# A change to a kernel

A Trainium2 kernel in raw Bass. Each change is traced through the code before it is run; then its result is given, and at the end why.

## The inputs

The reference program's inputs, by name, type and shape:

~~~text
x: float32 [4, 512, 512]
ctx_2048: float32 [4, 64, 512]
mask_BxS2_ik0: int32 [4, 64]
g_xattn: float32 [1]
g_ffn: float32 [1]
L0_xattn_Wq: float32 [512, 512]
L0_xattn_bq: float32 [512]
L0_xattn_Wk: float32 [512, 512]
L0_xattn_bk: float32 [512]
L0_xattn_Wv: float32 [512, 512]
L0_xattn_bv: float32 [512]
L0_xattn_Wo: float32 [512, 512]
L0_xattn_bo: float32 [512]
L0_xattn_ln_gamma: float32 [512]
L0_xattn_ln_beta: float32 [512]
L0_xattn_residual_scale: float32 []
L0_ffn_gate_weight: float32 [8, 512]
L0_ffn_gate_up_proj: float32 [8, 2048, 512]
L0_ffn_down_proj: float32 [8, 512, 1024]
~~~

## The kernel

This version passes the check below. Parts that the changes do not touch are left out, as marked.

~~~python
import concourse.bass as bass
from concourse import mybir
from contextlib import ExitStack
ALU = mybir.AluOpType
ACT = mybir.ActivationFunctionType
AX = mybir.AxisListType
F32 = mybir.dt.float32
F32R = mybir.dt.float32r
I32 = mybir.dt.int32
F16 = mybir.dt.float16
P = 128
H = 512
KC = H // P
NB = 4
S = 512
TT = S // P
# ... lines 17 to 23 left out
I = 1024
TOPK = 2
GU = 4
DH = 2
PW = 4 * 512
# ... lines 29 to 32 left out
EPS = 1e-5
# ... lines 34 to 36 left out
HW = H + E
# ... lines 38 to 40 left out
def flamingo_gated_block(nc, x, ctx_t, consts, w_attn, b_rows, w_exp, out):
    st = ExitStack()
    with st:
        def sb(name, shape, dt=F32, scope=st):
            return scope.enter_context(nc.sbuf_tensor(name, shape, dt))
        def sem(name):
            return st.enter_context(nc.semaphore(name))
        bank = [st.enter_context(nc.psum_tensor(f"bank{i}", [P, 512], F32)) for i in range(8)]
        h_dram = nc.dram_tensor("h_rows", [TOK + P, HW], F32).ap()
        h_rows = h_dram.rearrange("(n p) d -> n p d", p=P)[:, :, 0:H]
        h_cw = h_dram.rearrange("(n p) d -> p n d", p=P)[:, 0:NT, H:HW]
        pad_cw = h_dram.rearrange("(n p) d -> n p d", p=P)[NT][:, H:HW]
# ... lines 53 to 61 left out
        tg = sb("tg", [P, 3])
# ... lines 63 to 78 left out
        pa = ExitStack()
# ... lines 80 to 85 left out
        wv_hi, wv_lo = (sb(n, [P, KC, H], F32R, vws) for n in ("wv_hi", "wv_lo"))
        vws.close()
        dh = sb("dh", [P, TT, H], F32, pa)
        xr = sb("xr", [P, TT, H], F32, pa)
        wq_hi, wq_lo = (sb(n, [P, KC, H], F32R, pa) for n in ("wq_hi", "wq_lo"))
# ... lines 91 to 93 left out
        wo_hi, wo_lo = (sb(n, [P, KC, H], F32R, pa) for n in ("wo_hi", "wo_lo"))
        kvw = ExitStack()
        wk_hi, wk_lo = (sb(n, [P, KC, H], F32R, kvw) for n in ("wk_hi", "wk_lo"))
# ... lines 97 to 108 left out
        v_all = sb("v_all", [P, NB + 1, H], F32, pa)
# ... lines 110 to 115 left out
        bo_two = sb("bo_two", [P, H], F32R, pa)
# ... lines 117 to 121 left out
        xs = sb("xs", [P, TT, H], F32, pa)
        hs = sb("hs", [P, TT, H], F32, pa)
        rows = sb("rows", [P, 4, H], F32, pa)
# ... lines 125 to 129 left out
        mn_a = sb("mn_a", [P, TT], F32, pa)
        nm_a = sb("nm_a", [P, TT], F32, pa)
        st6 = sb("st6", [P, TT, 6], F32, pa)
        mv = sb("mv", [P, TT, 2], F32, pa)
# ... lines 134 to 139 stand in the diff
        nmh = sb("nmh", [P, TT], F32, pa)
        mhalf = sb("mhalf", [P, TT], F32, pa)
        pa.close()
        pe_ = ExitStack()
        raw = sb("raw", [P, GU + DH, PW], F32, pe_)
        g_hi = sb("g_hi", [P, GU, KC, 512], F32R, pe_)
        g_lo = sb("g_lo", [P, GU, KC, 512], F32R, pe_)
        dn_hi = sb("dn_hi", [P, DH, 4, H], F32R, pe_)
        dn_lo = sb("dn_lo", [P, DH, 4, H], F32R, pe_)
# ... lines 149 to 155 left out
        y_sb = sb("y_sb", [P, H], F32, pe_)
# ... lines 157 to 193 left out
        def f32(ap):
            return ap.bitcast(F32)
        wload = [sem(f"attn_weights{w}_loaded") for w in range(4)]
        cload, xload, rload, crload, setup = (sem(n) for n in
            ("constants_loaded", "x_loaded", "residual_loaded", "context_loaded", "pool_setup"))
        gates_ready, w_hi_done, w_lo_done = sem("gates_ready"), sem("attn_w_hi"), sem("attn_w_lo")
        dset, row_load = sem("vector_setup"), sem("bias_rows_loaded")
        wk_load = [sem(f"key_weight_chunk{k}_loaded") for k in range(1, KC)]
        wk_h, wk_l = sem("key_weight_hi"), sem("key_weight_lo")
        wv_load = [sem(f"value_weight_chunk{k}_loaded") for k in range(1, KC)]
        wv_h, wv_l = sem("value_weight_hi"), sem("value_weight_lo")
        ln_bias, ln_stats, ln_mean, ln_var, ln_rstd, hs_done = (sem(n) for n in
            ("ln_bias", "ln_stats", "ln_mean", "ln_var", "ln_rstd", "hs_done"))
        xt_tr, xt_h, xt_l = sem("xt_transposed"), sem("xt_hi_done"), sem("xt_lo_done")
        c_h, c_l, kv_mm, kv_sb, k_h, k_l, v_h, v_l = (sem(n) for n in
            ("context_hi", "context_lo", "kv_product", "kv_biased", "k_hi_placed", "k_lo_placed",
             "v_hi_placed", "v_lo_placed"))
        q_mm, q_h, q_l = sem("q_product"), sem("q_hi_done"), sem("q_lo_done")
        s_mm, s_clip, s_exp, e_h, e_l = (sem(n) for n in
            ("scores_product", "scores_clipped", "exp_done", "exp_hi_done", "exp_lo_done"))
        pair_mm, o_ev, den_c, den_r, r_h, r_l, r_mm, o_nd, o_h, o_l = (sem(n) for n in
            ("pair_product", "context_copied", "sums_copied", "sums_inverted", "inverse_hi", "inverse_lo",
             "inverse_spread", "context_normalised", "o_hi_done", "o_lo_done"))
        o_l2, last_xb = sem("o_lo_second_half_done"), sem("last_x_with_beta")
        d_mm, dstats, dmean, dvar, drstd, dgam, xb_done, x1_done = (sem(n) for n in
            ("delta_product", "delta_stats", "delta_mean", "delta_var", "delta_rstd",
             "delta_gamma", "x_with_beta", "x1_done"))
# ... lines 221 to 226 stand in the diff
        pad_store = sem("pad_rows_stored")
        gate_ones, gate_mm, gate_centred = (sem(n) for n in ("gate_mean_selector", "gate_mean_product", "gate_centred"))
        entry, entry_tok, entry_act, gap_done = (sem(n) for n in
            ("slot_entries_placed", "slot_entries_token", "slot_entries_by_act", "slot_entries_distance"))
        rt, rt_pool, rt_act, rt_pe = (sem(n) for n in ("routing_vector", "routing_pool", "routing_act", "routing_product"))
        slots, cw_ready, cw_store = sem("slots_ready"), sem("combine_weights_ready"), sem("combine_weights_stored")
        w_next, w_moved = sem("slot_weights_taken"), sem("slot_weights_moved")
        tables = sem("tables_ready")
        raw_in = [sem(f"raw_piece{p}_loaded") for p in range(GU + DH)]
        gu_hi, gu_split, dn_h, dn_split = (sem(n) for n in ("gu_hi_done", "gu_split_done", "down_hi_done", "down_split_done"))
        idx_g, idx_s, gath, scat = (sem(n) for n in ("gather_index", "scatter_index", "rows_gathered", "rows_scattered"))
        gt_tr, gt_h, gt_l = sem("slot_rows_transposed"), sem("slot_rows_hi"), sem("slot_rows_lo")
        gu_mm, silu_done, hid_done, hd_tr, hd_h, hd_l = (sem(n) for n in
            ("gate_up_product", "silu_done", "hidden_done", "hidden_transposed", "hidden_hi", "hidden_lo"))
        y_mm, y_ready, y_free = sem("down_product"), sem("y_ready"), sem("y_added")
        block = st.enter_context(nc.Block())
        def product3(eng, psum, a_hi, a_lo, b_hi, b_lo, n=KC, first=True, last=True):
            for k in range(n):
                for j, (a, b) in enumerate(((a_hi, b_hi), (a_hi, b_lo), (a_lo, b_hi))):
                    mm = eng.matmul(psum, a(k), b(k), start=(first and k == 0 and j == 0),
                                    stop=(last and k == n - 1 and j == 2))
            return mm
        k_bank = (bank[0], bank[1], bank[6], bank[7])
        LAST = NB - 1
        tail_bank = (bank[4], bank[5], bank[6], bank[7])
# ... lines 252 to 258 left out
        def plain(eng):
            eng.wait_ge(wload[0], 16)
        @block.sync
        def _(sp):
            sp.dma_start(c_raw[:, :, :], ctx_t).then_inc(crload, 16)
            for k in range(KC):
                sp.dma_start(raw[:, 0, k * H:(k + 1) * H], w_attn[0][:, k * H:(k + 1) * H]).then_inc(
                    wk_load[k - 1] if k else wload[0], 16)
            for k in range(KC):
                sp.dma_start(raw[:, 1, k * H:(k + 1) * H], w_attn[1][:, k * H:(k + 1) * H]).then_inc(
                    wv_load[k - 1] if k else wload[1], 16)
            sp.dma_start(xs[:, :, :], x_b[0]).then_inc(xload, 16)
            sp.dma_start(raw[:, 2, :], w_attn[2]).then_inc(wload[2], 16)
            sp.dma_start(rows[:, :, :], b_rows.partition_broadcast(P)).then_inc(row_load, 16)
            sp.dma_start(raw[:, 3, :], w_attn[3]).then_inc(wload[3], 16)
            for t in range(TT):
                sp.sem_inc(x1_store[t], 16)
                sp.sem_inc(h_store[t], 16)
            def stores(n):
                for t in range(TT):
# ... lines 279 to 281 left out
                    sp.dma_start(h_rows[n * TT + t], dh[:, t, :]).then_inc(h_store[t], 16)
# ... lines 283 to 301 left out
            for p in range(2):
                sp.dma_start(raw[:, p, :], w_exp[0, p]).then_inc(raw_in[p], 16)
            sp.wait_ge(d_mm, NT)
            for p in range(2, GU):
                sp.dma_start(raw[:, p, :], w_exp[0, p]).then_inc(raw_in[p], 16)
# ... lines 307 to 309 left out
            for t in range(TT):
                sp.wait_ge(x1_store[t], 16 * (NB + 1))
                sp.wait_ge(h_store[t], 16 * (NB + 1))
            sp.wait_ge(lg_done, TT + NT)
            for p in range(GU, GU + DH):
                sp.dma_start(raw[:, p, :], w_exp[0, p]).then_inc(raw_in[p], 16)
            sp.wait_ge(gath, 16)
            with sp.Fori(1, E) as e:
                for p in range(GU):
                    sp.wait_ge(gu_split, (e - 1) * GU + p + 1)
                    sp.dma_start(raw[:, p, :], w_exp[e, p]).then_inc(raw_in[p], 16)
                for p in range(DH):
                    sp.wait_ge(dn_split, (e - 1) * DH + p + 1)
                    sp.dma_start(raw[:, GU + p, :], w_exp[e, GU + p]).then_inc(raw_in[GU + p], 16)
        @block.vector
        def _(dve):
            dve.sem_inc(hd_l, 2)
            dve.sem_inc(lg_done, TT)
            dve.wait_ge(crload, 16)
            dve.wait_ge(c_h, 1)
            dve.tensor_tensor(c_lo[:, :, :], c_raw[:, :, :], f32(c_hi[:, :, :]), ALU.subtract).then_inc(c_l, 1)
# ... lines 331 to 341 stand in the diff
                        dve.wait_ge(xload, (n + 1) * 16)
                    bn = dve.bn_stats(st_a[:, t, :], xs[:, t, :])
                if TT - 1 not in tiles:
                    return
# ... lines 346 to 348 left out
                for t in range(TT):
                    bn = dve.bn_aggr(mv_a[:, t, :], st_a[:, t, :])
                bn.then_inc(ln_mean, 1)
                dve.wait_ge(ln_mean, n + 1)
                dve.tensor_scalar(mn_a[:, :], mv_a[:, :, 0], -1.0, None, ALU.mult)
                dve.tensor_scalar(ve_a[:, :], mv_a[:, :, 1], EPS, None, ALU.add).then_inc(ln_var, 1)
            def x_low(n, k, first=False):
                dve.wait_ge(xt_h, n * KC + k + 1)
                dve.tensor_tensor(xt_lo[:, k, :], (k_bank[k] if first else bank[k % 2])[:, :], f32(xt_hi[:, k, :]),
                                  ALU.subtract).then_inc(xt_l, 1)
            def q_low(n, m):
                dve.wait_ge(q_h, n * KC + m + 1)
                dve.scalar_tensor_tensor(out=q_lo[:, m, :], in0=bank[2 + m % 2][:, :], scalar=bcol[:, 0, m:m + 1],
                                         in1=f32(q_hi[:, m, :]), op0=ALU.add, op1=ALU.subtract).then_inc(q_l, 1)
            def k_low(n):
                for g in range(4):
# ... lines 365 to 367 left out
                    dve.tensor_tensor(kbd_lo[r, :, c], k_all[r, :, bass.ds(n * T, T)], f32(kbd_hi[r, :, c]),
                                      ALU.subtract).then_inc(k_l, 1)
            def v_low(n):
                for i in range(4):
# ... lines 372 to 374 left out
                    dve.tensor_tensor(vbd_lo[r, :, q, 2 * q + g, :], v_heads(n, q, g),
                                      f32(vbd_hi[r, :, q, 2 * q + g, :]), ALU.subtract).then_inc(v_l, 1)
            def invert_sums(n):
# ... lines 378 to 381 left out
                dve.tensor_scalar(r_two[0:LO_ROW + NH, :], rden[:, :], 1.0, None, ALU.mult).then_inc(r_h, 1)
                dve.wait_ge(r_h, n + 1)
                dve.tensor_tensor(r_two[2 * LO_ROW:3 * LO_ROW + NH, :], rden[:, :], f32(r_two[0:LO_ROW + NH, :]),
                                  ALU.subtract).then_inc(r_l, 1)
            def normalise(n, m):
# ... lines 387 to 393 stand in the diff
                    dve.wait_ge(drstd, n * TT + r + 1)
                    if last:
                        dve.wait_ge(last_xb, r + 1)
                        dve.wait_ge(x1_store[r], 16 * NB)
                        dve.wait_ge(h_tr, (n - 1) * TT + r + 1)
                    else:
                        dve.wait_ge(xb_done, n * TT + r + 1)
                    dve.scalar_tensor_tensor(out=xr[:, r, :], in0=dh[:, r, :], scalar=rs[:, r:r + 1],
                                             in1=(xs if last else xr)[:, r, :],
                                             op0=ALU.mult, op1=ALU.add).then_inc(x1_done, 1)
                    dve.wait_ge(x1_done, n * TT + r + 1)
# ... lines 405 to 410 stand in the diff
                    dve.wait_ge(hstats, n * TT + r + 1)
                    dve.bn_aggr(mvh[:, r, :], st6h[:, r, :]).then_inc(hmean, 1)
# ... lines 413 to 419 stand in the diff
                    dve.wait_ge(dmean, n * TT + u + 1)
                    dve.tensor_scalar(ve[:, u:u + 1], mv[:, u, 1:2], EPS, None, ALU.add).then_inc(dvar, 1)
                    dve.wait_ge(h_store[u], (n + 1) * 16)
                    dve.scalar_tensor_tensor(out=dh[:, u, :], in0=delta[:, :], scalar=mv[:, u, 0:1],
                                             in1=rows[:, 2, :], op0=ALU.subtract, op1=ALU.mult).then_inc(dgam, 1)
            def keep_logits(n, t):
                dve.wait_ge(lg_mm, n * TT + t + 1)
                dve.wait_ge(hrstd, n * TT + t + 1)
                dve.tensor_scalar(logits[:, bass.ds(n * TT + t, 1), :].rearrange("p a e -> p (a e)"),
                                  h_bank(t, True)[:, 0:E], rsh[:, t:t + 1], None, ALU.mult).then_inc(lg_done, 1)
            def clip(b, s, first=False):
                dve.wait_ge(s_mm, b * PAIRS + s + 1)
                if not first:
                    dve.wait_ge(s_exp, b * PAIRS + s - 1)
                dve.tensor_scalar(sc[:, s % 2, :], bank[4 + s % 2][:, :], lim[:, bass.ds(b, 1)], -CLIP,
# ... lines 435 to 441 stand in the diff
                dve.wait_ge(setup, 22)
                dve.tensor_scalar(bo_two[0:1, :], rows[0:1, 1, :], 1.0, None, ALU.mult).then_inc(bo_done, 1)
                dve.tensor_scalar(bo_two[LO_ROW:LO_ROW + 1, :], rows[LO_ROW:LO_ROW + 1, 1, :], 1.0, None,
                                  ALU.mult).then_inc(bo_done, 1)
                dve.wait_ge(bo_done, 2)
                dve.tensor_tensor(bo_two[LO_ROW:LO_ROW + 1, :], rows[LO_ROW:LO_ROW + 1, 1, :],
                                  f32(bo_two[LO_ROW:LO_ROW + 1, :]), ALU.subtract).then_inc(bo_done, 1)
            v_bank = {3: bank[5], 0: bank[4], 1: bank[3], 2: bank[0]}
            def v_bias(i, places):
                dve.wait_ge(kv_mm, i + 2)
                for place in places:
                    dve.tensor_tensor(v_all[:, place, :], v_bank[V_ORDER[i]][:, :], rows[:, 0, :],
                                      ALU.add).then_inc(kv_sb, 1)
            def batch(b, back):
                if back:
# ... lines 457 to 462 left out
                    update_and_residual(b - 1, 0, None)
                    clip(b, 6)
                    clip(b, 7)
                    update_and_residual(b - 1, 1, 0)
                    x_low(b + 1, 0)
                    x_low(b + 1, 1)
                    update_and_residual(b - 1, 2, 1)
# ... lines 470 to 485 left out
                if back:
                    update_and_residual(b - 1, 3, 2)
                    update_and_residual(b - 1, None, 3)
# ... lines 489 to 503 left out
            for k in range(KC):
                dve.wait_ge(wk_h, k + 1)
                dve.tensor_tensor(wk_lo[:, k, :], raw[:, 0, k * H:(k + 1) * H], f32(wk_hi[:, k, :]),
                                  ALU.subtract).then_inc(wk_l, 1)
            for k in range(KC):
                dve.wait_ge(wv_h, k + 1)
                dve.tensor_tensor(wv_lo[:, k, :], raw[:, 1, k * H:(k + 1) * H], f32(wv_hi[:, k, :]),
                                  ALU.subtract).then_inc(wv_l, 1)
# ... lines 512 to 514 left out
            for m in range(KC):
                kb = dve.tensor_scalar(k_all[:, m, :], k_bank[m][:, 0:NB * T], bcol[:, 1, m:m + 1], None, ALU.add)
                if m % 2 == 1:
                    kb.then_inc(kv_sb, 1)
            dve.tensor_scalar(tg[:, 2:3], gsc[:, 2:3], 0.0, 0.3, ALU.max, ALU.min).then_inc(dset, 1)
            dve.tensor_scalar(lim[:, :], mask_sb[:, :], 0.5, 2.0 * CLIP, ALU.is_gt, ALU.mult).then_inc(dset, 1)
# ... lines 521 to 525 left out
            dve.tensor_tensor(gate_w, gate_w, bank[2][:, 0:E].unsqueeze(1).to_broadcast([P, KC, E]),
                              ALU.subtract).then_inc(gate_centred, 1)
            for k in range(KC):
                x_low(0, k, True)
            v_bias(1, (1,))
            k_low(0)
            q_low(0, 0)
            dve.wait_ge(dset, 2)
# ... lines 534 to 539 stand in the diff
            q_low(0, 2)
            def normalise_half(half, m):
                cols = slice(half * (S // 2), (half + 1) * (S // 2))
                if half == 0:
                    dve.wait_ge(r_mm, LAST * KC + m + 1)
                    dve.wait_ge(o_ev, NT)
                dve.tensor_tensor(o_un[:, m, cols], tail_bank[m][:, cols], o_un[:, m, cols], ALU.mult).then_inc(o_nd, 1)
            def first_half_low(m):
                dve.wait_ge(o_h, LAST * KC + m + 1)
                dve.tensor_tensor(o_lo[:, m, 0:S // 2], o_un[:, m, 0:S // 2], f32(o_hi[:, m, 0:S // 2]),
                                  ALU.subtract).then_inc(o_l, 1)
# ... lines 551 to 558 left out
            update_and_residual(LAST - 1, 0, None)
            update_and_residual(LAST - 1, 1, 0)
            invert_sums(LAST)
            normalise_half(0, 0)
            for m in range(1, KC):
                normalise_half(0, m)
                first_half_low(m - 1)
# ... lines 566 to 576 stand in the diff
                dve.tensor_tensor(dst.rearrange("p k n -> p (k n)"), raw[:, p, :],
                                  f32(hi.rearrange("p k n -> p (k n)")), ALU.subtract).then_inc(done, 1)
            def first_gu(p):
                dve.wait_ge(gu_hi, p + 1)
# ... lines 581 to 592 left out
            def choose(c, lg, m):
                link(dve.tensor_reduce(m[:, :, 0], lg, AX.X, ALU.max))
                link(dve.tensor_tensor(eq[:, :, :], lg, bc(m[:, :, :]), ALU.is_equal))
                link(dve.scalar_tensor_tensor(out=tmp3[:, :, :], in0=eq[:, :, :], scalar=-float(E),
                                              in1=iota_e[:, :, :], op0=ALU.mult, op1=ALU.add))
# ... lines 598 to 600 left out
            link(dve.scalar_tensor_tensor(out=lg2[:, :, :], in0=oh[:, 0, :, :], scalar=NEG_BIG,
                                          in1=logits[:, :, :], op0=ALU.mult, op1=ALU.add))
            choose(1, lg2[:, :, :], m2)
            link(dve.tensor_tensor(wk[:, 1, :], m2[:, :, 0], m1[:, :, 0], ALU.subtract))
            diff_step[0] = step[0]
            dve.memset(sel[:, NT, :], 0.0)
            link(dve.tensor_tensor(sel[:, 0:NT, :], oh[:, 0, :, :], oh[:, 1, :, :], ALU.add))
            sel_step[0] = step[0]
            dve.wait_ge(rt_act, 1)
            link(dve.tensor_scalar(wden[:, :], wk[:, 1, :], 1.0, None, ALU.add))
            link(dve.reciprocal(wk[:, 0, :], wden[:, :]))
            link(dve.tensor_scalar(wk[:, 0, :], wk[:, 0, :], tg[:, 1:2], None, ALU.mult))
            link(dve.tensor_tensor(wk[:, 1, :], wk[:, 1, :], wk[:, 0, :], ALU.mult))
# ... lines 614 to 618 left out
            link(dve.tensor_reduce(tl[:, :, 0], cmp_n[:, :, :], AX.X, ALU.add))
            link(dve.tensor_tensor(trm[:, :, :], tri[:, :, :],
                                   tl[:, :, 0].unsqueeze(1).to_broadcast([P, E, E]), ALU.mult))
            link(dve.tensor_reduce(tend[:, :, 0], trm[:, :, :], AX.X, ALU.add))
            link(dve.tensor_tensor(base[:, :], tend[:, :, 0], tl[:, :, 0], ALU.subtract))
            link(dve.scalar_tensor_tensor(out=slot_no[:, :, :], in0=base[:, :].unsqueeze(1).to_broadcast(NE3), scalar=float(P),
                                          in1=bank[0][:, 0:NT * E].rearrange("p (t e) -> p t e", e=E),
                                          op0=ALU.mult, op1=ALU.add))
            link(dve.tensor_tensor(prod[:, :, :, :], oh[:, :, :, :], slot_no[:, :, :].unsqueeze(1).to_broadcast(NE4),
                                   ALU.mult))
            link(dve.tensor_reduce(rank[:, :, :], prod[:, :, :, :], AX.X, ALU.add))
# ... lines 630 to 642 left out
            link(dve.tensor_tensor(tok_tile[:, 0, :, :], tok_tile[:, 0, :, :],
                                   tok1[:, :].unsqueeze(2).to_broadcast(by_tile), ALU.mult))
# ... lines 645 to 649 left out
            link(dve.tensor_scalar(tz[:, :], bank[2][:, 0:SLOTT], 0.0, pidx[:, 0:1], ALU.is_equal, ALU.mult))
            link(dve.scalar_tensor_tensor(out=slot_idx[:, :], in0=bank[2][:, 0:SLOTT], scalar=-1.0, in1=tz[:, :],
                                          op0=ALU.add, op1=ALU.add))
# ... lines 653 to 655 left out
            link(dve.tensor_reduce(tabf[:, :, 0], ind[:, 0:E - 1, :].rearrange("p e n -> p n e"), AX.X, ALU.add))
            link(dve.memset(tabf[:, :, 1:4], 0.0))
            link(dve.tensor_tensor(tabf[:, 0:SLOTT - 1, 1], tabf[:, 1:SLOTT, 0], tabf[:, 0:SLOTT - 1, 0], ALU.subtract))
# ... lines 659 to 665 left out
            dve.tensor_tensor(gt_lo[:, :, :].rearrange("p k n -> p (k n)"), bank[6][:, :],
                              f32(gt_hi[:, :, :].rearrange("p k n -> p (k n)")), ALU.subtract).then_inc(gt_l, 1)
# ... lines 668 to 671 left out
            with dve.Fori(0, used) as g:
                expert = dve.value_load(tile_tab[0:1, bass.ds(g, 1), 0:1].rearrange("p a b -> p (a b)"), min_val=0, max_val=E - 1)
                last = dve.value_load(tile_tab[0:1, bass.ds(g, 1), 1:2].rearrange("p a b -> p (a b)"), min_val=0, max_val=1)
                first = dve.value_load(tile_tab[0:1, bass.ds(g, 1), 2:3].rearrange("p a b -> p (a b)"), min_val=0, max_val=1)
                def hidden_lo(p):
                    dve.wait_ge(hd_h, g * GU + p + 1)
                    dve.tensor_tensor(hd_lo[:, 2 * p:2 * p + 2, :].rearrange("p k n -> p (k n)"),
                                      bank[4 + p % 2][:, 0:256],
                                      f32(hd_hi[:, 2 * p:2 * p + 2, :].rearrange("p k n -> p (k n)")),
                                      ALU.subtract).then_inc(hd_l, 1)
# ... lines 682 to 689 left out
                for p in range(GU):
                    dve.wait_ge(silu_done, g * GU + p + 1)
                    dve.tensor_tensor(hid[:, p, :], silu[:, p, :], bank[p][:, 256:512], ALU.mult).then_inc(hid_done, 1)
# ... lines 693 to 703 left out
                dve.tensor_tensor(gt_lo[:, :, :].rearrange("p k n -> p (k n)"), bank[6][:, :],
                                  f32(gt_hi[:, :, :].rearrange("p k n -> p (k n)")), ALU.subtract).then_inc(gt_l, 1)
# ... lines 706 to 709 left out
        def _(pool):
# ... lines 711 to 715 left out
            pool.memset(ht[:, 0, 0, :], 1.0 / H).then_inc(gate_ones, 1)
# ... lines 717 to 733 left out
            def ln_inverse(n):
# ... lines 735 to 737 left out
                pool.tensor_tensor(nm_a[:, :], mn_a[:, :], rs_a[:, :], ALU.mult).then_inc(ln_bias, 1)
            def o_low(n, m):
                pool.wait_ge(o_h, n * KC + m + 1)
                pool.tensor_tensor(o_lo[:, m, :], o_un[:, m, :], f32(o_hi[:, m, :]), ALU.subtract).then_inc(o_l, 1)
            def add_beta(n, t):
                pool.wait_ge(rload, (n + 1) * 16)
                pool.tensor_tensor(xr[:, t, :], xr[:, t, :], rows[:, 3, :], ALU.add).then_inc(xb_done, 1)
            def inverse_delta(n, t):
                pool.wait_ge(dvar, n * TT + t + 1)
                pool.tensor_tensor(rs[:, t:t + 1], ve[:, t:t + 1], mhalf[:, 0:1], ALU.pow).then_inc(drstd, 1)
            def inverse_h(n, t):
# ... lines 749 to 752 left out
                pool.tensor_scalar(nmh[:, t:t + 1], mvh[:, t, 0:1], rsh[:, t:t + 1], -1.0,
                                   ALU.mult, ALU.mult).then_inc(hbias, 1)
            def ex_low(b, s):
                pool.wait_ge(e_h, b * PAIRS + s + 1)
                pool.tensor_tensor(ex_lo[:, s % RING, :], ex[:, s % 2, :], f32(ex_hi[:, s % RING, :]),
                                   ALU.subtract).then_inc(e_l, 1)
            def batch(b, back):
                if back:
# ... lines 761 to 766 left out
                    inverse_delta(b - 1, 0)
                    add_beta(b - 1, 1)
                    add_beta(b - 1, 2)
                    inverse_delta(b - 1, 1)
# ... lines 771 to 774 left out
                    inverse_delta(b - 1, 2)
                    inverse_h(b - 1, 1)
                    inverse_delta(b - 1, 3)
# ... lines 778 to 808 left out
            for half in range(2):
                cols = slice(half * (S // 2), (half + 1) * (S // 2))
                pool.dma_start(out_rows[NT][:, cols], f32(r_two[:, :])).then_inc(pad_store, 16)
                pool.dma_start(h_rows[NT][:, cols], f32(r_two[:, :])).then_inc(pad_store, 16)
            pool.dma_start(pad_cw, f32(r_two[:, 0:E])).then_inc(pad_store, 16)
            ex_low(0, 0)
            ex_low(0, 1)
            batch(0, False)
# ... lines 817 to 822 stand in the diff
            for m in range(KC):
                o_low(LAST - 1, m)
            ex_low(LAST, 4)
            ex_low(LAST, 5)
            add_beta(LAST - 1, 0)
            ex_low(LAST, 6)
            ex_low(LAST, 7)
            inverse_delta(LAST - 1, 0)
            for t in range(1, TT):
# ... lines 832 to 851 stand in the diff
                if t < 2:
                    pool.wait_ge(x1_done, LAST * TT + t + 1)
                    last_x_beta(t + 2)
            pool.wait_ge(rt, weight_step[0])
            pool.tensor_tensor(w_oh[:, :, :, :], oh[:, :, :, :], wk[:, :, :].unsqueeze(3).to_broadcast(NE4),
                               ALU.mult).then_inc(rt_pool, 1)
            pool.wait_ge(rt_pool, 13)
            pool.tensor_tensor(cw[:, :, :], w_oh[:, 0, :, :], w_oh[:, 1, :, :], ALU.add).then_inc(cw_ready, 1)
# ... lines 860 to 862 left out
            pool.tensor_tensor(tok_tile[:, 1, :, :], tok_tile[:, 1, :, :], tok1[:, :].unsqueeze(2).to_broadcast(by_tile),
                               ALU.mult).then_inc(entry_tok, 1)
            pool.wait_ge(slots, 1)
            for t in range(TT):
                pool.wait_ge(h_store[t], 16 * (NB + 1))
            pool.wait_ge(cw_store, 16)
            pool.wait_ge(pad_store, 80)
            def gather(rows):
                pool.indirect_dma_start(out=xg[:, 0:HW], out_offset=None, in_=h_dram[:, :],
                                        in_offset=bass.IndirectOffsetOnAxis(ap=rows, axis=0)
# ... lines 873 to 883 left out
            with pool.Fori(0, used) as g:
# ... lines 885 to 897 left out
                pool.indirect_dma_start(out=out[:, :],
                                        out_offset=bass.IndirectOffsetOnAxis(ap=s_idx[:, 0:1], axis=0),
                                        in_=y_sb[:, :], in_offset=None,
                                        compute_op=ALU.add).then_inc(scat, 16)
# ... lines 902 to 907 left out
        def _(act):
            act.sem_inc(y_free, 1)
            act.wait_ge(crload, 16)
            act.activation(c_hi[:, :, :], c_raw[:, :, :], ACT.Copy).then_inc(c_h, 1)
# ... lines 912 to 922 stand in the diff
                    act.activation(hs[:, t, :], xs[:, t, :], ACT.Identity, scale=rs_a[:, t:t + 1],
                                   bias=nm_a[:, t:t + 1]).then_inc(hs_done, 1)
            def x_high(n, chunks=range(KC), first=False):
                for k in chunks:
                    act.wait_ge(xt_tr, n * KC + k + 1)
                    act.activation(xt_hi[:, k, :], (k_bank[k] if first else bank[k % 2])[:, :], ACT.Copy).then_inc(xt_h, 1)
            def q_high(n, m):
                act.wait_ge(q_mm, n * KC + m + 1)
                act.activation(q_hi[:, m, :], bank[2 + m % 2][:, :], ACT.Identity,
                               bias=bcol[:, 0, m:m + 1]).then_inc(q_h, 1)
            def k_high(n):
                for g in range(4):
                    r = slice(g * HD, g * HD + HD)
                    act.activation(kbd_hi[r, :, (g % 2) * T:(g % 2) * T + T], k_all[r, :, bass.ds(n * T, T)],
                                   ACT.Copy).then_inc(k_h, 1)
            def v_high(n):
                for i in range(4):
                    q, g = i // 2, i % 2
                    act.activation(vbd_hi[g * T:g * T + T, :, q, 2 * q + g, :], v_heads(n, q, g),
                                   ACT.Copy).then_inc(v_h, 1)
            def o_high(n, m):
                act.wait_ge(o_nd, n * KC + m + 1)
                act.activation(o_hi[:, m, :], o_un[:, m, :], ACT.Copy).then_inc(o_h, 1)
            def normalise_h(n, t):
                act.wait_ge(x1_done, n * TT + t + 1)
                act.wait_ge(hbias, n * TT + t + 1)
                act.activation(dh[:, t, :], xr[:, t, :], ACT.Identity, scale=rsh[:, t:t + 1],
                               bias=nmh[:, t:t + 1]).then_inc(h_done, 1)
            def h_copy(n, t, tail=False):
# ... lines 952 to 954 left out
                act.activation(ht[:, t % 2, :, :].rearrange("p k n -> p (k n)"), h_bank(t, tail)[:, :],
                               ACT.Copy).then_inc(h_ev, 1)
            def keep_logits(n, t):
                act.wait_ge(lg_mm, n * TT + t + 1)
                act.wait_ge(hrstd, n * TT + t + 1)
                act.activation(logits[:, bass.ds(n * TT + t, 1), :].rearrange("p a e -> p (a e)"),
                               h_bank(t, False)[:, 0:E], ACT.Copy, scale=rsh[:, t:t + 1]).then_inc(lg_done, 1)
            def exp_and_high(b, s, first=False):
# ... lines 963 to 965 left out
                act.activation(ex[:, s % 2, :], sc[:, s % 2, :], ACT.Exp, scale=INV_SCALE).then_inc(s_exp, 1)
# ... lines 967 to 969 left out
                act.activation(ex_hi[:, s % RING, :], ex[:, s % 2, :], ACT.Copy).then_inc(e_h, 1)
            def o_copy(b, m, back):
# ... lines 972 to 974 left out
                act.activation(o_un[:, m, :], bank[6][:, :], ACT.Copy).then_inc(o_ev, 1)
            def copy_sums(b):
                act.wait_ge(pair_mm, b * PAIRS + PAIRS)
                for half in range(2):
                    dn = act.activation(den[half * LO_ROW:half * LO_ROW + NH, :],
                                        bank[7][0:NH, half * (S // 2):(half + 1) * (S // 2)], ACT.Copy, scale=1.0 + 1e-8)
                dn.then_inc(den_c, 1)
            def batch(b, back):
                def exps(s):
                    act.wait_ge(s_clip, b * PAIRS + s + 1)
                    act.wait_ge(e_l, b * PAIRS + s - 1)
                    act.activation(ex[:, s % 2, :], sc[:, s % 2, :], ACT.Exp, scale=INV_SCALE).then_inc(s_exp, 1)
# ... lines 987 to 989 left out
                    act.activation(ex_hi[:, s % RING, :], ex[:, s % 2, :], ACT.Copy).then_inc(e_h, 1)
                if back:
# ... lines 992 to 1000 left out
                    exps(7)
                    normalise_h(b - 1, 0)
                    o_copy(b, 2, back)
# ... lines 1004 to 1013 stand in the diff
                    o_copy(b, 1, back)
                    x_high(b + 1, range(0, 2))
                    exps(6)
# ... lines 1017 to 1019 left out
                act.wait_ge(s_mm, b * PAIRS + PAIRS)
                k_high(b + 1)
                if back:
# ... lines 1023 to 1028 stand in the diff
                    h_copy(b - 1, 1)
                    keep_logits(b - 1, 0)
                copy_sums(b)
                o_copy(b, 3, back)
# ... lines 1033 to 1051 left out
            for k in range(KC):
                act.wait_ge(wk_load[k - 1] if k else wload[0], 16)
                act.activation(wk_hi[:, k, :], raw[:, 0, k * H:(k + 1) * H], ACT.Copy).then_inc(wk_h, 1)
            act.dma_start(cst[:, :], consts).then_inc(cload, 16)
            for k in range(KC):
                act.wait_ge(wv_load[k - 1] if k else wload[1], 16)
                act.activation(wv_hi[:, k, :], raw[:, 1, k * H:(k + 1) * H], ACT.Copy).then_inc(wv_h, 1)
            split_weight(2)
            act.wait_ge(cload, 16)
            act.activation(tg[:, 0:2], gsc[:, 0:2], ACT.Tanh).then_inc(gates_ready, 1)
            normalise_x(0)
            x_high(0, first=True)
            act.wait_ge(setup, 22)
# ... lines 1065 to 1070 stand in the diff
            exp_and_high(0, 0, True)
            exp_and_high(0, 1, True)
            q_high(0, 2)
            batch(0, False)
            with act.Fori(1, LAST) as b:
                batch(b, True)
            def o_high_half(half):
                cols = slice(half * (S // 2), (half + 1) * (S // 2))
                act.wait_ge(d_mm, (LAST - 1 + half) * TT + 2 * (1 - half))
                for m in range(KC):
                    act.wait_ge(o_nd, (LAST + half) * KC + m + 1)
                    act.activation(o_hi[:, m, cols], o_un[:, m, cols], ACT.Copy).then_inc(o_h, 1)
# ... lines 1083 to 1088 left out
            exp_and_high(LAST, 6)
            exp_and_high(LAST, 7)
            o_copy(LAST, 2, True)
            copy_sums(LAST)
# ... lines 1093 to 1110 stand in the diff
                act.wait_ge(raw_in[p], 16)
                split_hi(g_hi[:, p, :, :], p, gu_hi)
            for t in range(TT):
                h_copy(NB - 1, t, tail=True)
                normalise_h(NB - 1, t)
            act.wait_ge(d_mm, NT)
# ... lines 1117 to 1124 left out
            for i in range(BY_ACT):
                t = NT - BY_ACT + i
                act.activation(gap[:, i, :], iota_p[:, :], ACT.Abs, scale=-1.0, bias=place_f[:, 1, t:t + 1]).then_inc(gap_done, 1)
            for i in range(BY_ACT):
                act.wait_ge(gap_done, i + 1)
                act.activation(oh_place[:, 1, NT - BY_ACT + i, :], gap[:, i, :], ACT.Relu, scale=-1.0,
                               bias=one_col[:, 0:1]).then_inc(entry_act, 1)
            act.wait_ge(tables, 1)
            act.wait_ge(gt_tr, 1)
            act.activation(gt_hi[:, :, :].rearrange("p k n -> p (k n)"), bank[6][:, :], ACT.Copy).then_inc(gt_h, 1)
            act.activation(w_nxt[:, :], xg[:, H:H + 1], ACT.Copy).then_inc(w_next, 1)
            act.wait_ge(w_next, 1)
            act.activation(w_cur[:, :], w_nxt[:, :], ACT.Copy).then_inc(w_moved, 1)
            used = act.value_load(n_tiles[0:1, 0:1], min_val=1, max_val=MAXT)
            act.preload_act_table(ACT.Silu)
            with act.Fori(0, used) as g:
                expert = act.value_load(tile_tab[0:1, bass.ds(g, 1), 0:1].rearrange("p a b -> p (a b)"), min_val=0, max_val=E - 1)
                last = act.value_load(tile_tab[0:1, bass.ds(g, 1), 1:2].rearrange("p a b -> p (a b)"), min_val=0, max_val=1)
                first = act.value_load(tile_tab[0:1, bass.ds(g, 1), 2:3].rearrange("p a b -> p (a b)"), min_val=0, max_val=1)
                def hidden_hi(p):
                    act.wait_ge(hd_tr, g * GU + p + 1)
                    act.activation(hd_hi[:, 2 * p:2 * p + 2, :].rearrange("p k n -> p (k n)"),
                                   bank[4 + p % 2][:, 0:256], ACT.Copy).then_inc(hd_h, 1)
# ... lines 1148 to 1155 left out
                for p in range(GU):
# ... lines 1157 to 1160 left out
                    if p < 3:
                        with act.If(last):
# ... lines 1163 to 1169 left out
                act.activation(gt_hi[:, :, :].rearrange("p k n -> p (k n)"), bank[6][:, :], ACT.Copy).then_inc(gt_h, 1)
                act.wait_ge(w_moved, g + 1)
                act.activation(w_nxt[:, :], xg[:, bass.ds(expert + last + H, 1)], ACT.Copy).then_inc(w_next, 1)
                with act.If(last):
# ... lines 1174 to 1177 left out
                act.activation(y_sb[:, :], bank[7][:, :], ACT.Copy, scale=w_cur[:, 0:1]).then_inc(y_ready, 1)
                act.wait_ge(y_ready, g + 2)
                act.wait_ge(w_next, g + 2)
                act.activation(w_cur[:, :], w_nxt[:, :], ACT.Copy).then_inc(w_moved, 1)
        @block.tensor
        def _(pe):
# ... lines 1184 to 1188 left out
            def x_transposes(n, chunks=range(KC)):
                pe.wait_ge(hs_done, n * TT + TT)
                for k in chunks:
                    if k >= 2:
                        pe.wait_ge(xt_l, n * KC + k - 1)
                    for t in range(TT):
                        tr = pe.transpose(bank[k % 2][:, t * P:(t + 1) * P], hs[:, t, k * P:(k + 1) * P], ident[:, :])
                    tr.then_inc(xt_tr, 1)
            def first_x_transposes():
                for t in range(TT):
                    pe.wait_ge(hs_done, t + 1)
                    for k in range(KC):
                        tr = pe.transpose(k_bank[k][:, t * P:(t + 1) * P], hs[:, t, k * P:(k + 1) * P], ident[:, :])
                        if t == TT - 1:
                            tr.then_inc(xt_tr, 1)
            def q_product(n, m):
                for k in range(KC):
                    if m == 0:
                        pe.wait_ge(xt_l, n * KC + k + 1)
                    mm = product3(pe, bank[2 + m % 2][:, :], lambda _: wq_hi[:, k, m * P:(m + 1) * P],
                                  lambda _: wq_lo[:, k, m * P:(m + 1) * P], lambda _: xt_hi[:, k, :],
                                  lambda _: xt_lo[:, k, :], n=1, first=(k == 0), last=(k == KC - 1))
# ... lines 1211 to 1241 left out
            def spread(n, m):
# ... lines 1243 to 1247 left out
                for half in range(2):
                    cols = slice(half * (S // 2), (half + 1) * (S // 2))
# ... lines 1250 to 1252 left out
            def o_product(n, t):
                if t >= 2:
                    pe.wait_ge(dgam, n * TT + t - 1)
# ... lines 1256 to 1262 left out
                pe.matmul(bank[2 + t % 2][:, :], two_rows[:, :], bo_two[:, :], start=False, stop=True).then_inc(d_mm, 1)
            def last_spread():
# ... lines 1265 to 1267 left out
                for m in range(KC):
                    for half in range(2):
                        cols = slice(half * (S // 2), (half + 1) * (S // 2))
# ... lines 1271 to 1273 left out
            def last_o_product(t):
# ... lines 1275 to 1284 left out
                pe.matmul(tail_bank[t][:, :], two_rows[:, :], bo_two[:, :], start=False, stop=True).then_inc(d_mm, 1)
# ... lines 1286 to 1319 left out
            def batch(b, back):
# ... lines 1321 to 1346 left out
                if back:
                    pe.wait_ge(dgam, b * TT - 1)
# ... lines 1349 to 1354 left out
                if back:
                    pe.wait_ge(dgam, b * TT)
# ... lines 1357 to 1373 left out
            for k in range(KC):
                pe.wait_ge(wk_l, k + 1)
                for m in range(KC):
                    mm = product3(pe, k_bank[m][:, 0:NB * T], lambda _: wk_hi[:, k, m * P:(m + 1) * P],
                                  lambda _: wk_lo[:, k, m * P:(m + 1) * P], lambda _: c_hi[:, k, 0:NB * T],
                                  lambda _: c_lo[:, k, 0:NB * T], n=1, first=(k == 0), last=(k == KC - 1))
# ... lines 1380 to 1391 left out
            pe.wait_ge(w_lo_done, 1)
# ... lines 1393 to 1432 left out
            last_o_product(2)
            router(LAST - 1, 2)
            h_transposes(LAST - 1, 3)
# ... lines 1436 to 1441 stand in the diff
                router(NB - 1, t, tail=True)
            stay_busy(22, bank[7])
            pe.wait_ge(rt_pool, 12)
            pe.wait_ge(rt, sel_step[0])
# ... lines 1446 to 1478 left out
            with pe.Fori(0, used) as g:
# ... lines 1480 to 1486 left out
                def down(c):
# ... lines 1488 to 1493 left out
                    mm = product3(pe, bank[7][:, :], lambda k: hd_hi[:, c, :], lambda k: hd_lo[:, c, :],
                                  lambda k: dn_hi[:, c // 4, c % 4, :], lambda k: dn_lo[:, c // 4, c % 4, :],
                                  n=1, first=(c == 0), last=(c == IC - 1))
# ... lines 1497 to 1515 left out
def kernel(x, ctx_2048, mask_BxS2_ik0, g_xattn, g_ffn, L0_xattn_Wq, L0_xattn_bq, L0_xattn_Wk, L0_xattn_bk,
# ... lines 1517 to 1527 left out
    w_attn = np.stack([by_rows(w).reshape(P, KC * H) for w in (L0_xattn_Wk, L0_xattn_Wv, L0_xattn_Wq, L0_xattn_Wo)])
# ... lines 1529 to 1535 left out
    dn = np.asarray(L0_ffn_down_proj).reshape(E, H, DH, 4, P).transpose(0, 2, 4, 3, 1)
    w_exp = np.concatenate([gu.reshape(E, GU, P, PW), dn.reshape(E, DH, P, PW)], axis=1)
    ins = dict(x=np.asarray(x).reshape(TOK, H), ctx_t=ctx_t, consts=consts, w_attn=w_attn, b_rows=b_rows, w_exp=w_exp)
# ... lines 1539 to 1547 left out
~~~

## The check

Each version is built for the chip and then run in the instruction-level simulator with its race detector on. The run must end, and the outputs must be finite and agree with the reference within bounds. A version can fail by a data race, a semaphore race, a deadlock, NaN or inf, wrong values, a read of memory that it has not written, or a refusal by the build. The simulator fills memory that was never written with NaN and refuses most reads of bytes that still belong to an earlier tile.

## Change 1, to the kernel above

~~~diff
--- before.py
+++ after.py
@@ -134,6 +134,9 @@
         ve = sb("ve", [P, TT], F32, pa)
         rs = sb("rs", [P, TT], F32, pa)
         st6h = sb("st6h", [P, TT, 6], F32, pa)
+        wo_sum = sb("wo_sum", [P, KC], F32, pa)
+        wo_mean = sb("wo_mean", [P, KC], F32, pa)
+        d_squares = sb("d_squares", [P, 2 + TT], F32, pa)
         mvh = sb("mvh", [P, TT, 2], F32, pa)
         veh = sb("veh", [P, TT], F32, pa)
         rsh = sb("rsh", [P, TT], F32, pa)
@@ -221,6 +224,8 @@
         hstats, hmean, hvar, hrstd, hbias, h_done = (sem(n) for n in
             ("h_stats", "h_mean", "h_var", "h_rstd", "h_bias", "h_done"))
         bo_done = sem("delta_bias_split")
+        wo_summed, wo_mean_done, wo_centred = sem("wo_summed"), sem("wo_mean_done"), sem("wo_centred")
+        bo_mean, d_sq = sem("delta_bias_mean"), sem("delta_squared")
         h_tr, h_ev, lg_mm, lg_done = (sem(n) for n in ("h_transposed", "h_evacuated", "logits_product", "logits_done"))
         x1_store = [sem(f"x1_tile{t}_stored") for t in range(TT)]
         h_store = [sem(f"h_tile{t}_stored") for t in range(TT)]
@@ -331,11 +336,7 @@
             def split_weight(w):
                 hi, lo = (a.rearrange("p k n -> p (k n)") for a in weight_halves[w])
                 dve.wait_ge(w_hi_done, w - 1)
-                if w == 3:
-                    dve.scalar_tensor_tensor(out=lo, in0=raw[:, w, :], scalar=tg[:, 2:3], in1=f32(hi),
-                                             op0=ALU.mult, op1=ALU.subtract).then_inc(w_lo_done, 1)
-                else:
-                    dve.tensor_tensor(lo, raw[:, w, :], f32(hi), ALU.subtract).then_inc(w_lo_done, 1)
+                dve.tensor_tensor(lo, raw[:, w, :], f32(hi), ALU.subtract).then_inc(w_lo_done, 1)
             def ln_statistics(n, tiles=range(TT)):
                 for t in tiles:
                     if t == 0:
@@ -387,7 +388,7 @@
                 dve.wait_ge(r_mm, n * KC + m + 1)
                 dve.wait_ge(o_ev, n * KC + m + 1)
                 dve.tensor_tensor(o_un[:, m, :], bank[m % 2][:, :], o_un[:, m, :], ALU.mult).then_inc(o_nd, 1)
-            def update_and_residual(n, u, r, last=False):
+            def update_and_residual(n, u, r, last=False, squared=False):
                 delta = None if u is None else tail_bank[u] if last else bank[2 + u % 2]
                 if r is not None:
                     dve.wait_ge(dgam, n * TT + r + 1)
@@ -405,6 +406,7 @@
                     dve.bn_stats(st6h[:, r, :], xr[:, r, :]).then_inc(hstats, 1)
                 if u is not None:
                     dve.wait_ge(d_mm, n * TT + u + 1)
+                if u is not None and not squared:
                     dve.bn_stats(st6[:, u, :], delta[:, :]).then_inc(dstats, 1)
                 if r is not None:
                     plain(dve)
@@ -413,7 +415,10 @@
                 if r is not None:
                     dve.wait_ge(hmean, n * TT + r + 1)
                     dve.tensor_scalar(veh[:, r:r + 1], mvh[:, r, 1:2], EPS, None, ALU.add).then_inc(hvar, 1)
-                if u is not None:
+                if u is not None and squared:
+                    dve.wait_ge(h_store[u], (n + 1) * 16)
+                    dve.tensor_tensor(dh[:, u, :], delta[:, :], rows[:, 2, :], ALU.mult).then_inc(dgam, 1)
+                elif u is not None:
                     plain(dve)
                     dve.wait_ge(dstats, n * TT + u + 1)
                     dve.bn_aggr(mv[:, u, :], st6[:, u, :]).then_inc(dmean, 1)
@@ -435,7 +440,12 @@
                                   ALU.min, ALU.max).then_inc(s_clip, 1)
             def scale_rows():
                 dve.wait_ge(gates_ready, 1)
-                dve.tensor_scalar(rows[:, 1, :], rows[:, 1, :], tg[:, 2:3], None, ALU.mult).then_inc(dset, 1)
+                dve.bn_stats(st6h[:, 0, :], rows[:, 1, :]).then_inc(bo_mean, 1)
+                dve.wait_ge(bo_mean, 1)
+                dve.bn_aggr(mvh[:, 0, :], st6h[:, 0, :]).then_inc(bo_mean, 1)
+                dve.wait_ge(bo_mean, 2)
+                dve.tensor_scalar(rows[:, 1, :], rows[:, 1, :], mvh[:, 0, 0:1], tg[:, 2:3],
+                                  ALU.subtract, ALU.mult).then_inc(dset, 1)
                 dve.tensor_scalar(rows[:, 2:4, :], rows[:, 2:4, :], tg[:, 0:1], None, ALU.mult).then_inc(dset, 1)
             def split_bias():
                 dve.wait_ge(dset, 5)
@@ -534,6 +544,8 @@
             dve.tensor_scalar(lim[:, :], lim[:, :], -CLIP, None, ALU.add).then_inc(dset, 1)
             dve.wait_ge(dset, 3)
             q_low(0, 1)
+            dve.wait_ge(wo_summed, 1)
+            dve.tensor_scalar(wo_mean[:, :], wo_sum[:, :], -1.0 / H, None, ALU.mult).then_inc(wo_mean_done, 1)
             clip(0, 0, True)
             clip(0, 1, True)
             v_low(0)
@@ -566,11 +578,12 @@
             first_half_low(KC - 1)
             for m in range(KC):
                 normalise_half(1, m)
-            update_and_residual(LAST - 1, 2, 1)
-            update_and_residual(LAST - 1, 3, 2)
+            update_and_residual(LAST - 1, 2, 1, squared=True)
+            update_and_residual(LAST - 1, 3, 2, squared=True)
+            update_and_residual(LAST, 0, None, last=True, squared=True)
             update_and_residual(LAST - 1, None, 3)
-            for t in range(TT + 1):
-                update_and_residual(LAST, t if t < TT else None, t - 1 if t > 0 else None, last=True)
+            for t in range(1, TT + 1):
+                update_and_residual(LAST, t if t < TT else None, t - 1, last=True, squared=True)
             for t in range(TT):
                 keep_logits(NB - 1, t)
             def split_lo(dst, hi, p, done):
@@ -817,6 +830,11 @@
             pool.wait_ge(dset, 5)
             with pool.Fori(1, LAST) as b:
                 batch(b, True)
+            def deviation(n, u):
+                i = (n - LAST + 1) * TT + u - 2
+                pool.wait_ge(d_sq, i + 1)
+                pool.tensor_scalar(ve[:, u:u + 1], d_squares[:, i:i + 1], 1.0 / H, EPS, ALU.mult, ALU.add).then_inc(dvar, 1)
+                inverse_delta(n, u)
             def last_x_beta(t):
                 pool.wait_ge(hs_done, NT)
                 pool.tensor_tensor(xs[:, t, :], xs[:, t, :], rows[:, 3, :], ALU.add).then_inc(last_xb, 1)
@@ -832,20 +850,21 @@
                 add_beta(LAST - 1, t)
             inverse_delta(LAST - 1, 1)
             inverse_h(LAST - 1, 0)
+            deviation(LAST - 1, 2)
             for m in range(KC):
                 pool.wait_ge(o_h, NT + m + 1)
                 pool.tensor_tensor(o_lo[:, m, S // 2:S], o_un[:, m, S // 2:S], f32(o_hi[:, m, S // 2:S]),
                                    ALU.subtract).then_inc(o_l2, 1)
-            inverse_delta(LAST - 1, 2)
+            deviation(LAST - 1, 3)
             inverse_h(LAST - 1, 1)
             last_x_beta(0)
-            inverse_delta(LAST - 1, 3)
             inverse_h(LAST - 1, 2)
             last_x_beta(1)
+            deviation(LAST, 0)
             inverse_h(LAST - 1, 3)
             for t in range(TT + 1):
-                if t < TT:
-                    inverse_delta(LAST, t)
+                if 0 < t < TT:
+                    deviation(LAST, t)
                 if t >= 1:
                     pool.wait_ge(lg_done, LAST * TT + t)
                     inverse_h(LAST, t - 1)
@@ -912,11 +931,24 @@
             def split_weight(w):
                 act.wait_ge(wload[w], 16)
                 hi = weight_halves[w][0].rearrange("p k n -> p (k n)")
-                if w == 3:
-                    act.wait_ge(dset, 1)
-                    act.activation(hi, raw[:, w, :], ACT.Copy, scale=tg[:, 2:3]).then_inc(w_hi_done, 1)
-                else:
-                    act.activation(hi, raw[:, w, :], ACT.Copy).then_inc(w_hi_done, 1)
+                act.activation(hi, raw[:, w, :], ACT.Copy).then_inc(w_hi_done, 1)
+            def sum_output_weights():
+                act.wait_ge(wload[3], 16)
+                act.wait_ge(dset, 1)
+                for k in range(KC):
+                    cols = raw[:, 3, k * H:(k + 1) * H]
+                    a = act.activation(cols, cols, ACT.Copy, scale=tg[:, 2:3], accum_out=wo_sum[:, k:k + 1])
+                a.then_inc(wo_summed, 1)
+            def centre_output_weights(chunks):
+                act.wait_ge(wo_mean_done, 1)
+                for k in chunks:
+                    cols = raw[:, 3, k * H:(k + 1) * H]
+                    act.activation(cols, cols, ACT.Identity, bias=wo_mean[:, k:k + 1]).then_inc(wo_centred, 1)
+            def square_delta(n, u):
+                i = (n - LAST + 1) * TT + u - 2
+                act.wait_ge(d_mm, n * TT + u + 1)
+                delta = tail_bank[u] if n == LAST else bank[2 + u % 2]
+                act.activation(hs[:, u, :], delta[:, :], ACT.Square, accum_out=d_squares[:, i:i + 1]).then_inc(d_sq, 1)
             def normalise_x(n, tiles=range(TT)):
                 act.wait_ge(ln_bias, n + 1)
                 for t in tiles:
@@ -1004,10 +1036,12 @@
                     x_high(b + 1, range(2, KC))
                     normalise_h(b - 1, 1)
                 else:
+                    centre_output_weights((0, 1))
                     for s in (2, 3):
                         exps(s)
                     q_high(b, 3)
                     o_copy(b, 0, back)
+                    centre_output_weights((2, 3))
                     exps(4)
                     exps(5)
                     normalise_x(b + 1)
@@ -1023,6 +1057,7 @@
                     h_copy(b - 1, 0)
                     normalise_h(b - 1, 2)
                 else:
+                    act.wait_ge(wo_centred, KC)
                     split_weight(3)
                 q_high(b + 1, 0)
                 if back:
@@ -1065,6 +1100,7 @@
             act.wait_ge(kv_sb, 2)
             k_high(0)
             q_high(0, 0)
+            sum_output_weights()
             q_high(0, 1)
             act.wait_ge(kv_sb, 6)
             v_high(0)
@@ -1093,18 +1129,24 @@
             o_copy(LAST, 3, True)
             normalise_h(LAST - 1, 0)
             h_copy(LAST - 1, 0)
+            square_delta(LAST - 1, 2)
             o_high_half(0)
             o_high_half(1)
+            square_delta(LAST - 1, 3)
             keep_logits(LAST - 1, 0)
             h_copy(LAST - 1, 1)
+            square_delta(LAST, 0)
             normalise_h(LAST - 1, 1)
             keep_logits(LAST - 1, 1)
             h_copy(LAST - 1, 2)
+            square_delta(LAST, 1)
             normalise_h(LAST - 1, 2)
             h_copy(LAST - 1, 3)
             keep_logits(LAST - 1, 2)
+            square_delta(LAST, 2)
             normalise_h(LAST - 1, 3)
             keep_logits(LAST - 1, 3)
+            square_delta(LAST, 3)
             def split_hi(dst, p, done):
                 act.activation(dst.rearrange("p k n -> p (k n)"), raw[:, p, :], ACT.Copy).then_inc(done, 1)
             def first_gu(p):
@@ -1436,6 +1478,7 @@
             last_o_product(3)
             router(LAST - 1, 3)
             pe.wait_ge(dgam, LAST * TT + 1)
+            pe.wait_ge(d_sq, 3)
             for t in range(TT):
                 h_transposes(NB - 1, t, tail=True)
                 stay_busy(6, tail_bank[0])
~~~

### Trace

1. Hunks in order.
- Allocation: `wo_sum` and `wo_mean` [128,4], `d_squares` [128,6] in `pa`; `mvh` and later names shift by a few bytes.
- Semaphores: `wo_summed`, `wo_mean_done`, `wo_centred`, `bo_mean`, `d_sq`.
- Vector `split_weight`: the `w == 3` scaling goes.
- `update_and_residual`: new `squared` path; no `bn_stats`, `bn_aggr` or `ve` there.
- `scale_rows`: mean of `rows[:, 1, :]` through `st6h`/`mvh` column 0.
- Vector main: `wo_mean`; tail calls reordered, `squared=True`.
- Pool: `deviation` replaces `inverse_delta` for the last six tiles.
- Scalar: `sum_output_weights`, `centre_output_weights` in place in `raw[:, 3]`; `square_delta` reads delta banks, writes `hs` and `d_squares`.
- Tensor: `pe.wait_ge(d_sq, 3)`.

2. Is the algebra kept? Delta's mean over its 512 columns is removed if each weight row and the bias are centred. `accum_out=wo_sum[:, k:k + 1]` sums 512 columns of one row per partition, and `-1.0 / H` gives the negative mean. The bias becomes (bo - mean) * `tg[:, 2:3]`. The scale `tg[:, 2:3]` is applied once, in place. The variance is then the square sum times 1/512 plus EPS, as `deviation` writes. Values agree up to rounding.

3. Who orders `raw[:, 3]`? Scalar waits `wload[3]` at 16 and `dset` at 1, the `tg[:, 2:3]` increment. Four in-place copies follow, the last raising `wo_summed`. Vector waits 1, writes `wo_mean`, raises `wo_mean_done`; Scalar then centres chunks 0,1 and later 2,3. The ScalarE queue is strict FIFO, and this round trip separates the passes. `act.wait_ge(wo_centred, KC)` wants 4 and gets 4 before `split_weight(3)`. Vector's low half waits `w_hi_done` at 2. `batch(0, False)` is the only trip with the else branch, so centring happens once. Closed.

4. Can that round trip deadlock? Scalar runs `q_high(0, 0)`, the sums, `q_high(0, 1)`; Vector runs `q_low(0, 1)`, then waits `wo_summed`. The sums need only a load and an early `dset`, so `q_h` reaches 2 and Vector proceeds. Scalar's `wo_mean_done` wait comes after `q_high(0, 2)` and the first two exponentials; those need Vector's clips, which follow `wo_mean`. No cycle appears.

5. `scale_rows`: `bo_mean` goes 0, 1, 2 with a wait after each write. Both pointer scalars are fp32, so they share a dtype, as one instruction requires. `st6h` and `mvh` column 0 are later rewritten by the same engine. Each new name is written before its first read.

6. Indices of `d_squares`, with LAST = 3: (2,2) gives 0, (2,3) gives 1, (3,0) gives 2, (3,3) gives 5. Width 6 fits. Scalar issues the squares in that order, so `d_sq` is 1 to 6, and `deviation` waits i + 1. Pool reads the matching column.

7. `dvar` now has two writers. Vector's last increment makes 10, for (2,1). Pool's `inverse_delta(LAST - 1, 1)` waits for 10 before `deviation(LAST - 1, 2)` makes 11. Then come 12, 13, 14, 15, 16. The writers are ordered. `drstd` keeps the same order. `dstats` and `dmean` stop at 10, and no later printed wait asks for more.

8. Does the square output destroy live `hs`? Its last transposes are for batch 3, issued before `d_mm` reaches 11; Scalar has already waited on their `xt_tr` in `x_high(b + 1, ...)`. Rewriting `hs[:, 2]` for (3,2) comes after `normalise_h(LAST - 1, 2)`, whose `x1_done` descends from `d_sq` 1 through `drstd`. Tile 3 has the same chain. The omitted layout lines prevent an exact aliasing map, but Scalar's `first_gu` splits stand after all squares, and Vector's depend on `d_sq` 6.

9. Tail deadlock? Scalar's `square_delta(2, 2)` wants `d_mm` 11, whose product wants `dgam` 9, raised by Vector's `update_and_residual(LAST - 1, 0, None)`. Vector's moved (3,0) call wants `d_mm` 13 and `h_store[0]` at 64; that store is of batch 2 tile 0, normalised earlier by Scalar. Pool's `deviation(LAST, 0)` wants `d_sq` 3, which follows `h_copy(LAST - 1, 1)`; that needs tile 1's residual, already done. At the end `deviation(LAST, 3)` wants 6, after `keep_logits(LAST - 1, 3)`, which needs no batch-3 reciprocal. No cycle is found; Tensor lines 1393 to 1431 are left out.

10. Are the delta banks released safely to Tensor? Before the final transposes it waits `dgam` 13 and `d_sq` 3, covering tiles (2,2), (2,3), (3,0). Later tiles reach the transposes through `x1_done`, `drstd` and `d_sq`. The visible write-after-read closes.

11. Are the two readers of a delta bank ordered with each other? For (2,2) Scalar does `act.wait_ge(d_mm, n * TT + u + 1)`, here 11, then `ACT.Square` over `bank[2]`. Vector waits the same `d_mm` 11, then `h_store[2]` at 48, then runs `dve.tensor_tensor(dh[:, u, :], delta[:, :], rows[:, 2, :], ALU.mult)` over `bank[2]`. Vector never waits for `d_sq` before that read, and Scalar never waits for `dgam` 11 before the square. Vector's part for r = 1 waits `drstd` 10, which comes from tile 1 and not from square (2,2).

12. Could an indirect chain order them? `h_store[2]` at 48 records batch 1's store, which descends from an earlier Scalar write. Square (2,2) stands after `h_copy(LAST - 1, 0)`, tied to tile 0. Neither contains the other reader. For (2,3), Vector's r = 2 part needs `d_sq` 1, so only the previous square is ordered; square (2,3) and the product on `bank[3]` stay free.
For (3,0), Vector holds `d_mm` 13 and `h_store[0]` 64, and Scalar has `d_mm` 13 plus its batch-2 work; both read `bank[4]`. For (3,1), `drstd` 13 gives `d_sq` 3, not 4. The gap recurs on every squared tile.

13. Does read against read matter? The replaced code had `bn_stats` and the gamma product on Vector alone, so one engine read each delta bank. The Trainium skill's PSUM page states that ScalarE and VectorE reading one bank and quadrant at once raise `PSUM_COLLISION`, reads against reads included, and return wrong data. Both reads cover all 128 partitions and 512 columns. In `q_low`, by contrast, `dve.wait_ge(q_h, ...)` puts Vector's PSUM read after Scalar's. The new pair has no such wait.

14. Weighing. Arithmetic, index counts, `dvar` handover and visible progress close. One fault remains: Scalar's square and Vector's gamma product read the same PSUM bank after the same `d_mm` with nothing between them, first on `bank[2]` for (2,2). Overlap depends on the schedule, but the missing order does not. The forecast is a PSUM bank conflict reported as a data race; the uncertainty is whether the detector counts two reads.

Verdict before the run: it fails with a data race (chance of passing: 42 in 100).

### Result

The version failed with a data race.

~~~text
PsumBankConflict: PSUM bank conflict (core 0): DVE READ(bank3) and the earlier Activation READ(bank3) both use PSUM bank 3, partitions 0-31, and nothing orders them: the earlier instruction is Activation instruction #237 and engine DVE is only synchronized with Activation instructions through #232.
Prior Instruction I-2163 : ACT Activation wait:S[delta_product]>=12 out=[dt.float32@hs_set+1536:[[2048, 128], [1, 512]], dt.float32@d_squares_set+1:[[6, 128], [1, 1]]] in=[dt.float32@bank3_set:[[512, 128], [1, 512]], 0, 1, 0] func=ActivationFunctionType.Square  update:S[delta_squared]++1
Current Instruction I-886 : DVE TensorTensor wait:S[h_tile3_stored]>=48 out=[dt.float32@dh_set+1536:[[2048, 128], [1, 512]]] in=[dt.float32@bank3_set:[[512, 128], [1, 512]], dt.float32@rows_set+1024:[[2048, 128], [1, 512]]] op=AluOpType.mult  update:S[delta_gamma]++1
~~~

## Trying a fix

Steps 11 to 13 found it; the message shows tile (2,3). Activation #237 squares `bank3` at `delta_product` 12 while the DVE product waits only `h_tile3_stored` 48. Tile (2,2) was ordered by `first_half_low`'s `o_h` 16, hence #232. Every squared product needs its own `d_sq` count.

~~~diff
--- before.py
+++ after.py
@@ -417,4 +417,5 @@
                     dve.tensor_scalar(veh[:, r:r + 1], mvh[:, r, 1:2], EPS, None, ALU.add).then_inc(hvar, 1)
                 if u is not None and squared:
+                    dve.wait_ge(d_sq, (n - LAST + 1) * TT + u - 1)
                     dve.wait_ge(h_store[u], (n + 1) * 16)
                     dve.tensor_tensor(dh[:, u, :], delta[:, :], rows[:, 2, :], ALU.mult).then_inc(dgam, 1)
~~~

The six products wait for `d_sq` 1 to 6, each the count of its own square, so both reads of every delta bank are ordered. Deadlock is the new risk. Square (3,0) needs `h_copy(LAST - 1, 1)`, whose residual precedes the wait, and later squares follow the same pattern. Tensor's order in lines 1393 to 1431 is unseen, and another fault may have been hidden, but neither looks likely. Chance of passing: 87 in 100.

The patched version passed the check.

The run confirms that the added wait removes the reported conflict and that the tail still ends; nothing was run on a chip. The patch cures the fault and gives up the possible overlap of square and product on the five tiles other than (2,2). "waits only `h_tile3_stored` 48" is false: the product also stands behind `d_mm` 12. "Every squared product needs its own `d_sq` count" is too wide: (2,2) was already ordered. The forecast guessed at Tensor's left-out lines.

## Why change 1 failed

The deciding rule is in the Trainium skill's PSUM page: two engines may not use one bank and quadrant unordered, reads against reads included. In the original kernel `bn_stats` and the gamma product both read the delta bank on Vector, so one engine read it. A chip would be harmed where the reads overlap: the page gives `PSUM_COLLISION` and wrong read data (not run).

The trace in hindsight. Steps 11 and 13 decided it: on every squared tile but (2,2), nothing orders the two readers of a delta bank behind their shared `d_mm`, and reads count.

Step 12 is incomplete at "Neither contains the other reader": that holds of the two chains it names, but a third orders the pair. It is false in "The gap recurs on every squared tile". For (2,2), `square_delta(LAST - 1, 2)` precedes `o_high_half(0)` on Scalar, which raises `o_h` 13 to 16; Vector's `first_half_low(KC - 1)` waits `o_h` 16 before its (2,2) product.

Step 14 is false in "first on `bank[2]` for (2,2)": it is `bank[3]` for (2,3).

The result settles the doubt whether the detector counts two reads: it does. Step 9 rested partly on left-out Tensor lines and step 8 on left-out layout lines; the patched version's pass showed no further fault there.

To carry over. When an access to PSUM moves to another engine while the first engine still reads or writes the same bank and quadrant, check that a semaphore orders the two accesses, tile by tile, even if both are reads. Include indirect waits, such as an earlier wait on a compute instruction that stands later in the other engine's queue.
